# A change to a kernel

A Trainium2 kernel in raw Bass. Each change is traced through the code before it is run; then its result is given, and at the end why.

## The inputs

From the reference program:

~~~python
kernel_name = 'mk_gnn_resnorm_d1_gnn_r8_827ac8'
_drawn_inputs = setup_inputs
def setup_inputs(seed: int=0):
    np.random.seed(seed)
    _w = jnp.asarray
    def _rec_inputs():
        import jax
        import jax.numpy as jnp
        _gk = jax.random.key(seed)
        x = -0.000202 + 1 * jax.random.normal(jax.random.fold_in(_gk, 1), (12500, 64), jnp.float32)
        src = jax.random.randint(jax.random.fold_in(_gk, 2), (200000,), 0, 12500, jnp.int32)
        dst = jnp.minimum((12500 * jax.random.uniform(jax.random.fold_in(_gk, 3), (200000,)) ** 2.0).astype(jnp.int32), 99999)
        _o = jnp.argsort(dst, stable=True)
        src = src[_o]
        dst = dst[_o]
        edge_attr_41 = -0.000138925 + 0.999911 * jax.random.normal(jax.random.fold_in(_gk, 12), (200000, 41), jnp.float32)
        return (x, src, dst, edge_attr_41)
    x, src, dst, edge_attr_41 = _rec_inputs()
    def _L0_gnn_setup():
        import jax, jax.numpy as jnp
        import numpy as np
        N_NODES = 12500
        N_EDGES = 150000
        NODE_F = 64
        EDGE_F = 41
        EPS = 1e-05
        def _bn(x, gamma, beta):
            m = x.mean(axis=0)
            v = x.var(axis=0)
            return gamma * (x - m) * jax.lax.rsqrt(v + EPS) + beta
        key = jax.random.key(seed)
        ks = jax.random.split(key, 12)
        cat = 2 * NODE_F + EDGE_F
        return {'node_feats': jax.random.normal(ks[0], (N_NODES, NODE_F), dtype=jnp.float32), 'edge_feats': jax.random.normal(ks[1], (N_EDGES, EDGE_F), dtype=jnp.float32), 'src': jax.random.randint(ks[2], (N_EDGES,), 0, N_NODES, dtype=jnp.int32), 'dst': jax.random.randint(ks[3], (N_EDGES,), 0, N_NODES, dtype=jnp.int32), 'W1': jax.random.normal(ks[4], (NODE_F, cat), dtype=jnp.float32) / np.sqrt(cat), 'b1': jnp.zeros((NODE_F,), dtype=jnp.float32), 'W2': jax.random.normal(ks[5], (NODE_F, cat), dtype=jnp.float32) / np.sqrt(cat), 'b2': jnp.zeros((NODE_F,), dtype=jnp.float32), 'g1': jnp.ones((NODE_F,), dtype=jnp.float32), 'bt1': jnp.zeros((NODE_F,), dtype=jnp.float32), 'g2': jnp.ones((NODE_F,), dtype=jnp.float32), 'bt2': jnp.zeros((NODE_F,), dtype=jnp.float32), 'g3': jnp.ones((NODE_F,), dtype=jnp.float32), 'bt3': jnp.zeros((NODE_F,), dtype=jnp.float32)}
    _L0_gnn_all = _L0_gnn_setup()
    _L0_gnn_in = {k: v for k, v in _L0_gnn_all.items() if k in ('W1', 'b1', 'W2', 'b2', 'g1', 'bt1', 'g2', 'bt2', 'g3', 'bt3')}
    del _L0_gnn_all
    return {'x': x, 'src': src, 'dst': dst, 'edge_attr_41': edge_attr_41, 'L0_gnn_W1': _L0_gnn_in['W1'], 'L0_gnn_b1': _L0_gnn_in['b1'], 'L0_gnn_W2': _L0_gnn_in['W2'], 'L0_gnn_b2': _L0_gnn_in['b2'], 'L0_gnn_g1': _L0_gnn_in['g1'], 'L0_gnn_bt1': _L0_gnn_in['bt1'], 'L0_gnn_g2': _L0_gnn_in['g2'], 'L0_gnn_bt2': _L0_gnn_in['bt2'], 'L0_gnn_g3': _L0_gnn_in['g3'], 'L0_gnn_bt3': _L0_gnn_in['bt3']}
def setup_inputs(seed=0):
    import zlib
    import numpy as np
    out = dict(_drawn_inputs(seed))
    spreads = {'L0_gnn_b1': (0.0, 2.0),
     'L0_gnn_b2': (0.0, 0.1),
     'L0_gnn_g1': (1.0, 0.6),
     'L0_gnn_bt1': (0.0, 0.8),
     'L0_gnn_g2': (1.0, 0.6),
     'L0_gnn_bt2': (0.0, 2.0),
     'L0_gnn_g3': (1.0, 0.2),
     'L0_gnn_bt3': (0.0, 0.1)}
    factors = {}
    for name, (base, spread) in spreads.items():
        noise = np.random.default_rng([zlib.crc32(name.encode()), seed]).standard_normal(out[name].shape)
        drawn = base * np.exp(spread * noise) if base else spread * noise
        out[name] = jnp.asarray(drawn.astype(out[name].dtype))
    for name, factor in factors.items():
        out[name] = (out[name] * factor).astype(out[name].dtype)
    return out
~~~

## The kernel

This version passes the check below. Parts that the changes do not touch are left out, as marked.

~~~python
import numpy as np
import concourse.bass as bass
from concourse import mybir
from contextlib import ExitStack
F32 = mybir.dt.float32
I32 = mybir.dt.int32
ALU = mybir.AluOpType
ACT = mybir.ActivationFunctionType
AX = mybir.AxisListType
N_NODES, N_EDGES, F, EDGE_F = 12500, 200000, 64, 41
EPS = 1e-5
P = 128
HALF = 512
TILES = HALF // P
GROUPS = N_EDGES // (2 * HALF)
CHUNK = 3
CHUNKS = GROUPS // CHUNK
T_HALF = (N_EDGES - GROUPS * 2 * HALF) // 2
T_P = 80
T_TILES = T_HALF // T_P
# ... lines 21 to 25 left out
WIN = 84
# ... lines 27 to 38 left out
        self.half, self.tile, self.tiles = half, tile, half // tile
FULL, RAGGED = Halves(HALF, P), Halves(T_HALF, T_P)
def after(eng, sem, count):
    if isinstance(count, int) and count <= 0:
        return
    eng.wait_ge(sem, count)
def rounds(eng, total, slots, body):
    for s in range(slots):
        body(s, s, 0)
    turns = total // slots
# ... lines 49 to 55 left out
        self.c, self.slot, self.turn = c, slot, turn
        ragged = isinstance(c, int) and c == CHUNKS
        self.size, self.groups = (RAGGED, 1) if ragged else (FULL, CHUNK)
    def cols(self, buf):
        return buf[:] if self.size is FULL else buf[:, 0, 0:self.size.half]
def pipeline(eng, slots, lag, body):
# ... lines 62 to 68 left out
    turns = CHUNKS // slots
    for t in range(3 * slots):
        step(t, t % slots, t // slots)
    with eng.Fori(3, turns) as i:
        for s in range(slots):
            step(i * slots + s, s, i)
    for t in range(turns * slots, CHUNKS + 1 + lag):
        step(t, t % slots, t // slots)
def build(nc, xt, x_nodes, src_t, src_r, dst_t, dst_r, dst_h, dst_hr, e_main,
          x, w_dst, w_src, w_edges, norms, out):
    ctx = ExitStack()
    with ctx:
        def dram(name, shape, dt=F32):
            return nc.dram_tensor(name, shape, dt, kind="Internal").ap()
        q_table = dram("q_table", [N_PAD, F])
        p_table = dram("p_table", [N_PAD, F])
        dst_f = dram("dst_f", [1, N_EDGES])
        base_f = dram("base_f", [1, HALVES])
        base_i = dram("base_i", [1, HALVES], I32)
        reach = dram("reach", [1, HALVES])
        edge_mem = dram("edge_mem", [GROUPS, P, HALF])
        near_mem = dram("near_mem", [GROUPS, P, TILES * WIN])
        edge_mem_r = dram("edge_mem_r", [P, T_HALF])
        def keep(name, shape, dt=F32):
            return ctx.enter_context(nc.sbuf_tensor(name, shape, dt))
        def sem(name):
            return ctx.enter_context(nc.semaphore(name))
        def chunk_of(c):
            return edge_mem[bass.ds(c * CHUNK, CHUNK)].rearrange("k p w -> p k w")
        ident = keep("ident", [P, P])
        fold = keep("fold", [P, P])
        base_s = keep("base_s", [1, HALVES], I32)
        base_c = keep("base_c", [1, CHUNKS + 1, 8], I32)
        flag = keep("flag", [1, 1], I32)
        beyond = keep("beyond", [1, 1])
        flag3 = keep("flag3", [1, 1], I32)
        rel = keep("rel", [P, GROUPS, 2 * TILES])
        rel_r = keep("rel_r", [T_P, 2 * T_TILES])
        dst_tf = keep("dst_tf", [P, GROUPS, 2 * TILES])
        dst_rf = keep("dst_rf", [T_P, 2 * T_TILES])
# ... lines 109 to 116 left out
        C_SLOTS = 12
        chunks = ctx.enter_context(ExitStack())
        s_all = chunks.enter_context(nc.sbuf_tensor("s_all", [P, C_SLOTS, CHUNK, HALF], F32))
        s_in = [s_all[:, s] for s in range(C_SLOTS)]
# ... lines 121 to 125 left out
        MORE = len(READY) - EARLY
        early = [agg[:, n * CHUNK * HALF:(n + 1) * CHUNK * HALF].rearrange("p (k w) -> p k w", k=CHUNK) for n in range(EARLY)]
        stage = ExitStack()
        with stage:
            def sb(name, shape, dt=F32):
                return stage.enter_context(nc.sbuf_tensor(name, shape, dt))
            S = 4
# ... lines 133 to 139 stand in the diff
            hot = [into_pair[s // 2][0:WIN, s % 2] for s in range(S)]
            e_in = [into_pair[s][WIN:WIN + E_ROWS] for s in range(2)]
            q_in = [with_w[s][0:Q_ROWS] for s in range(S)]
            d_in = sb("d_in", [WIN, 2, 2, HALF])
            near_pair = [sb(f"near_one{s}", [P, 2, TILES, WIN]) for s in range(2)]
            base_all = sb("base_all", [P, HALVES])
            z_pair = [sb(f"z_sb{s}", [P, 2, HALF]) for s in range(2)]
            z_sb = [z_pair[s // 2][:, s % 2] for s in range(S)]
            with_w_all = sb("with_w_all", [P, F])
            qw_in = with_w_all[0:WIN]
            w_both = sb("w_both", [P, 2, P])
            w_q, w_rows = w_both[:, 0], w_both[:, 1]
            stats = sb("stats", [P, GROUPS + 1, 6])
            x_in = [agg[:, n * PAIRS * P:(n + 1) * PAIRS * P].rearrange("p (b w) -> p b w", b=PAIRS) for n in range(BLOCKS)]
            in_sums, in_slots = agg[:, BLOCKS * PAIRS * P:], s_all[:, 7:].rearrange("p s k w -> p (s k w)")
            wide = PAIRS * 2 * P
            both_out = [(in_sums if n < 3 else in_slots)[:, n % 3 * wide:(n % 3 + 1) * wide] if n < 6 else in_slots[:, 3 * wide:4 * wide] for n in range(BLOCKS)]
            both_out = [block.rearrange("p (b k w) -> p b k w", b=PAIRS, k=2) for block in both_out]
            dst_hi = s_all[0:D_ROWS, 0:2].rearrange("p s k w -> p (s k) w")[:, 0:D_HALVES].bitcast(I32)
            dst_hf = s_all[0:D_ROWS, 2:4].rearrange("p s k w -> p (s k) w")[:, 0:D_HALVES]
# ... lines 160 to 168 stand in the diff
            low_r = sb("low_r", [2, 3, 1])
            low_i = sb("low_i", [D_ROWS, D_HALVES], I32)
            low_ri = sb("low_ri", [2, 1], I32)
            reach_row = sb("reach_row", [1, HALVES])
            farthest = sb("farthest", [1, 1])
            iota_p = sb("iota_p", [P, 1])
            win_col = sb("win_col", [P, WINDOWS])
            z_ps = [stage.enter_context(nc.psum_tensor(f"z_ps{s}", [P, HALF], F32)) for s in range(2)]
            xg_ps = [stage.enter_context(nc.psum_tensor(f"xg_ps{s}", [P, HALF], F32)) for s in range(3)]
            node_ps = stage.enter_context(nc.psum_tensor("node_ps", [P, HALF], F32))
            node_col = node_ps[:, 0:HALVES]
            q_ps = [stage.enter_context(nc.psum_tensor(f"q_ps{s}", [P, 4, 2 * F], F32)) for s in range(2)]
            both_ps = [bank.rearrange("p (b k w) -> p b k w", b=2, k=2) for bank in
                       (q_ps[0][:].rearrange("p b w -> p (b w)"), q_ps[1][:].rearrange("p b w -> p (b w)"), z_ps[0][:], z_ps[1][:])]
            xg_ps.append(q_ps[0][:].rearrange("p b w -> p (b w)"))
# ... lines 184 to 193 left out
            dst_cast, lows, bases_out, bases_in, flag_set = (sem(n) for n in ("dst_cast", "lows", "bases_out", "bases_in", "flag_set"))
            made, masks, prep = sem("made"), sem("masks"), sem("prep")
            loaded = [sem(f"loaded{s}") for s in range(2)]
            d_loaded = sem("d_loaded")
            q_low, q_high = ([sem(f"{n}{s}") for s in range(S)] for n in ("q_low", "q_high"))
            gathered = [sem(f"gathered{s}") for s in range(S)]
            ahead = [sem(f"ahead{s}") for s in range(S)]
# ... lines 201 to 207 stand in the diff
            aggr, paired, rooted, bn1_steps = sem("aggr"), sem("paired"), sem("rooted"), sem("bn1_steps")
            R_SLOT, R_TURN = GROUPS % S, GROUPS // S
            FETCH_AT = (GROUPS // S * S - 32) // 2
            COUNTED = GROUPS // S * S - S
            summary = stats[:, COUNTED - 1, 3:6]
            late_stats = stats[:].rearrange("p g k -> p (g k)")[:, COUNTED * 6 - 3:]
            summed_up = sem("summed_up")
            def is_ahead(g):
                return isinstance(g, int) and S <= g < 2 * S
            blk = stage.enter_context(nc.Block())
            @blk.sync
            def _(sp):
# ... lines 220 to 226 left out
                sp.dma_start(dst_tri, dst_r).then_inc(tiles_in, 16)
                sp.wait_ge(dst_cast, 2)
# ... lines 229 to 240 left out
                def fetch_ahead(n):
                    c = READY[n] if n < EARLY else GATED[n - EARLY]
                    last = ((c + 1) * CHUNK - 1) // 2
# ... lines 244 to 250 left out
                def spread_dst(j):
                    after(sp, hot_ready, j * 2)
                    if isinstance(j, int) and j == PAIRS_OF - 1:
                        sp.dma_start(d_in[:, 0], dst_f[:, j * 4 * HALF:MAIN].rearrange("a (h w) -> a h w", h=2).partition_broadcast(WIN)
# ... lines 255 to 257 left out
                    else:
                        sp.dma_start(d_in[:].rearrange("p q h w -> p (q h w)"), dst_f[:, bass.ds(j * 4 * HALF, 4 * HALF)].partition_broadcast(WIN)
                                     ).then_inc(d_loaded, 16)
                def four_bases(i):
                    _, bases = nc.values_load_multi_w_load_instructions(
                        base_s[:, bass.ds(i * 2 * S, 2 * S)], engines=[mybir.EngineType.SP], min_val=0, max_val=N_PAD - WIN,
                        skip_runtime_bounds_check_because="the bases are clipped to this range where they are made")
                    return bases
                def load(j, s, bases, general):
                    if isinstance(j, int) and FETCH_AT <= j and 2 * (j - FETCH_AT) < EARLY + C_SLOTS:
# ... lines 268 to 270 left out
                    if not isinstance(j, int) or j >= 2:
                        store_near(j - 2, s)
                        sp.wait_ge(e_copied, j * 2 - 2)
                    elif j == 0:
                        sp.wait_ge(ones_set, 2)
                    sp.dma_start(e_in[s], e_main[bass.ds(j, 1)].rearrange("a r q h w -> (a r) q h w")).then_inc(loaded[s], 16)
                    if not general:
                        for q in range(2):
                            sp.dma_start(q_in[2 * s + q][:, 0, :], q_table[bass.ds(bases[4 * s + 2 * q], Q_ROWS), :]).then_inc(q_low[2 * s + q], 16)
                    if general:
                        for q in range(2):
                            with sp.Fori(0, WINDOWS) as w:
                                sp.wait_ge(win_used, (j * 2 + q) * WINDOWS + w + 1)
                                sp.dma_start(qw_in[:], q_table[bass.ds(w * WIN, WIN), :]).then_inc(win_loaded, 16)
                def all_groups(general):
                    if general:
# ... lines 287 to 309 left out
                    all_groups(False)
                with sp.Else():
                    all_groups(True)
                sp.nop()
            @blk.gpsimd
            def _(gp):
# ... lines 316 to 322 stand in the diff
                        for h in range(2):
                            place = h * size.tiles + t
                            which = lists[:, place:place + 1]
                            gp.indirect_dma_start(out=to[0:size.tile, t, h, :], out_offset=None, in_=table,
                                                  in_offset=bass.IndirectOffsetOnAxis(ap=which, axis=0)).then_inc(done, 16)
                for t in (ident, fold):
                    gp.memset(t[:], 0.0).then_inc(masks, 1)
                gp.iota(iota_row[:], [[1, WIN]], base=0, channel_multiplier=0, allow_small_or_imprecise_dtypes=True).then_inc(made, 1)
                gp.iota(iota_p[:], [[0, 1]], base=0, channel_multiplier=1, allow_small_or_imprecise_dtypes=True).then_inc(made, 1)
                gp.iota(win_col[:], [[WIN, WINDOWS]], base=0, channel_multiplier=1, allow_small_or_imprecise_dtypes=True).then_inc(made, 1)
                for n, (t, off) in enumerate(((ident, 0), (fold, 0), (fold, -F), (fold, F))):
                    gp.wait_ge(masks, 2 + n)
# ... lines 335 to 349 stand in the diff
                    pe.wait_ge(x_loaded[n], 16)
                    for i, part in enumerate(PARTS_OF_BLOCK):
                        after(pe, v_copied if i % 2 else p_copied, (n - 1) * 2 + i // 2 + 1)
# ... lines 353 to 358 stand in the diff
                pe.wait_ge(masks, 6)
                def window(to, s, w, which, height, first, last):
# ... lines 361 to 378 stand in the diff
                        window(to, s, w, lambda h: with_w_all, P, True, False).then_inc(win_used, 1)
                        with pe.Fori(1, WINDOWS - 1) as k:
                            pe.wait_ge(win_loaded, (g * WINDOWS + k + 1) * 16)
                            pe.wait_ge(win_hot, g * WINDOWS + k + 1)
                            window(to, s, w, lambda h: with_w_all, WIN, False, False).then_inc(win_used, 1)
                        pe.wait_ge(win_loaded, (g + 1) * WINDOWS * 16)
# ... lines 385 to 424 stand in the diff
                spread = pe.value_load(flag[:], min_val=0, max_val=1)
                with pe.If(spread < 1):
                    all_groups(False)
                with pe.Else():
                    pe.sem_inc(win_used, 1)
                    all_groups(True)
            @blk.scalar
            def _(act):
                act.dma_start(w_rows, w_src).then_inc(w_in2, 16)
                act.dma_start(src_idx_r[:], src_r).then_inc(w_in2, 16)
                act.dma_start(gb[:], norms).then_inc(w_in2, 16)
# ... lines 436 to 441 stand in the diff
                        part = PARTS_OF_BLOCK[i]
                        act.wait_ge(projected, n * B_PARTS + i + 1)
                        act.activation(both_out[n][:, part], both_ps[i][:, 0:part.stop - part.start], ACT.Copy).then_inc(p_copied, 1)
                    act.wait_ge(v_copied, 2 * n + 2)
# ... lines 446 to 457 stand in the diff
                    act.activation(z_sb[s][:, 0:size.half], z_ps[s % 2][:, 0:size.half], ACT.Copy).then_inc(e_copied, 1)
                def store_pair(j, s):
                    act.wait_ge(z_copied, j * 2 + 2)
                    act.dma_start(edge_mem[bass.ds(j * 2, 2)].rearrange("k p w -> p k w"), z_pair[s][:]).then_inc(z_stored[s], 16)
                def four_bases(i):
                    _, bases = nc.values_load_multi_w_load_instructions(
                        base_s[:, bass.ds(i * 2 * S, 2 * S)], engines=[mybir.EngineType.Activation], min_val=0, max_val=N_PAD - WIN,
                        skip_runtime_bounds_check_because="the bases are clipped to this range where they are made")
                    return bases
                def load_q(s, turn, bases):
                    after(act, q_high[s], 16 * turn)
                    act.dma_start(q_in[s][:, 1, :], q_table[bass.ds(bases[2 * s + 1], Q_ROWS), :]).then_inc(q_high[s], 16)
                def four(i):
# ... lines 471 to 478 stand in the diff
                            store_pair(i * 2 + s // 2 - 1, (s // 2 - 1) % 2)
                act.wait_ge(bases_in, 3 * 16)
                act.wait_ge(q_stored, 16 * BLOCKS)
                bases = four_bases(0)
                for s in range(S):
                    load_q(s, 0, bases)
                for i in range(R_TURN):
                    four(i)
                for g in range(R_TURN * S, GROUPS):
                    copy_z(g, g % S, R_TURN, FULL)
                    if g % 2 == 0:
                        store_pair(g // 2 - 1, (g // 2 - 1) % 2)
                act.wait_ge(z_copied, GROUPS)
                act.dma_start(edge_mem[GROUPS - 1], z_sb[(GROUPS - 1) % S]).then_inc(z_stored[R_SLOT // 2], 16)
                copy_z(GROUPS, R_SLOT, R_TURN, RAGGED)
                act.wait_ge(z_copied, GROUPS + 1)
                act.dma_start(edge_mem_r, z_sb[R_SLOT][:, 0:T_HALF]).then_inc(z_stored[R_SLOT // 2], 16)
                for s in range(S):
                    act.wait_ge(q_high[s], 16 * (R_TURN + 1))
                act.preload_act_table_set("sqrt_and_others")
                for s in range(2):
                    act.wait_ge(z_stored[s], 16 * ((PAIRS_OF - s + 1) // 2 + (s == R_SLOT // 2)))
# ... lines 501 to 504 left out
            def _(v):
# ... lines 506 to 508 left out
                v.tensor_copy(dst_hf, dst_hi).then_inc(dst_cast, 1)
                v.tensor_copy(dst_rrf[:], dst_ri[:]).then_inc(dst_cast, 1)
                v.wait_ge(dst_cast, 2)
# ... lines 512 to 522 left out
                v.sem_inc(lows, 1)
# ... lines 524 to 539 left out
                v.tensor_copy(dst_rf[:], dst_tri).then_inc(tiles_cast, 1)
                v.wait_ge(tiles_cast, 2)
                v.tensor_tensor(rel[:].rearrange("p g (h t) -> p g h t", h=2), dst_tf[:].rearrange("p g (h t) -> p g h t", h=2),
                                base_all[:, 0:2 * GROUPS].rearrange("p (g h a) -> p g h a", h=2, a=1).broadcast_to([P, GROUPS, 2, TILES]),
                                ALU.subtract).then_inc(places_made, 1)
                v.tensor_tensor(rel_r[:].rearrange("p (h t) -> p h t", h=2), dst_rf[:].rearrange("p (h t) -> p h t", h=2),
                                base_all[0:T_P, 2 * GROUPS:].rearrange("p (h a) -> p h a", a=1).broadcast_to([T_P, 2, T_TILES]),
# ... lines 547 to 549 left out
                def near_of(j, s, turn):
                    if isinstance(j, int) and j == PAIRS_OF - 1:
                        to, places, shape = near_pair[s][:, 0], rel[:, GROUPS - 1:GROUPS, 0:TILES], [P, TILES, WIN]
                        places = places.rearrange("p k (t a) -> p (k t) a", a=1)
                        row = iota_ps.rearrange("p (a n) -> p a n", a=1)
                    else:
                        to, places, shape = near_pair[s][:], rel[:, bass.ds(j * 2, 2), 0:TILES], [P, 2, TILES, WIN]
                        places = places.rearrange("p k (t a) -> p k t a", a=1)
                        row = iota_ps.rearrange("p (a b n) -> p a b n", a=1, b=1)
                    after(v, near_stored[s], 16 * turn)
                    v.tensor_tensor(to, row.broadcast_to(shape), places.broadcast_to(shape), ALU.is_equal).then_inc(near_made, 1)
                def make_hot(g, s, turn, size, general):
                    if s % 2 == 0:
                        v.wait_ge(d_loaded, 32 * turn + 16 * (s // 2) + (32 if isinstance(g, int) and g == GROUPS - 1 else 16))
                    if not general:
                        shape = [WIN, 2, size.half]
                        v.tensor_tensor(hot[s][:, :, 0:size.half], d_in[:, s % 2, :, 0:size.half],
                                        node_col[0:WIN, bass.ds(g * 2, 2)].rearrange("p (h a) -> p h a", a=1).broadcast_to(shape),
                                        ALU.is_equal).then_inc(hot_ready, 1)
                    else:
                        v.sem_inc(bumps, 1)
                        with v.Fori(0, WINDOWS) as k:
                            v.wait_ge(win_used, g * WINDOWS + k + 1)
                            for h in range(2):
                                hots = v.tensor_scalar(hot[s][:, h, 0:size.half], d_in[:, s % 2, h, 0:size.half],
                                                       win_col[0:WIN, bass.ds(k, 1)], None, ALU.is_equal)
                            hots.then_inc(win_hot, 1)
                        v.wait_ge(win_hot, g * WINDOWS + WINDOWS)
                        v.sem_inc(hot_ready, 1)
                def group(g, s, turn, size, general):
                    lead = 1 if general else 2
                    if isinstance(g, int) and g + lead == GROUPS:
                        make_hot(GROUPS, R_SLOT, R_TURN, RAGGED, general)
                    elif not isinstance(g, int) or g + lead < GROUPS:
# ... lines 584 to 593 stand in the diff
                    if s % 2 == 1 and size is FULL:
                        near_of(turn * 2 + s // 2, s // 2, turn)
                    elif isinstance(g, int) and g == GROUPS - 1:
                        near_of(PAIRS_OF - 1, s // 2, turn)
                def all_groups(general):
                    make_hot(0, 0, 0, FULL, general)
                    if not general:
                        make_hot(1, 1, 0, FULL, False)
                    for g in range(2 * S):
                        group(g, g % S, g // S, FULL, general)
                    with v.Fori(2, GROUPS // S - 1) as i:
                        for s in range(S):
                            group(i * S + s, s, i, FULL, general)
                    v.wait_ge(z_counted, COUNTED)
                    v.bn_aggr(tmp[:, 10:12], stats[:, 0:COUNTED, :]).then_inc(summed_up, 1)
                    v.wait_ge(summed_up, 1)
                    v.tensor_scalar(summary[:, 0:1], tmp[:, 10:11], 0.0, float(COUNTED * HALF), ALU.mult, ALU.add).then_inc(summed_up, 1)
                    v.tensor_copy(summary[:, 1:2], tmp[:, 10:11]).then_inc(summed_up, 1)
                    v.tensor_scalar(summary[:, 2:3], tmp[:, 11:12], float(COUNTED * HALF), None, ALU.mult).then_inc(summed_up, 1)
                    for g in range(COUNTED, GROUPS):
                        group(g, g % S, g // S, FULL, general)
                    group(GROUPS, R_SLOT, R_TURN, RAGGED, general)
                    v.wait_ge(summed_up, 4)
                    norm_coefficients(v, late_stats, z_counted, GROUPS + 1, gb[:, 0:1], gb[:, 1:2], bn1,
# ... lines 618 to 627 left out
        with stage:
            def sb(name, shape, dt=F32):
                return stage.enter_context(nc.sbuf_tensor(name, shape, dt))
            s_buf_r = sb("s_buf_r", [P, T_HALF])
            more_pair = [sb(f"more{n}", [P, 2 * CHUNK, HALF]) for n in range(MORE // 2)]
            more = [more_pair[n // 2][:, n % 2 * CHUNK:(n % 2 + 1) * CHUNK] for n in range(MORE)]
# ... lines 634 to 653 left out
            def _(sp):
                def load(n, c, s, turn):
                    if n < S:
                        return
                    after(sp, s_counted, FIRST + n - S + 1)
# ... lines 659 to 675 left out
            def _(act):
                for n in range(EARLY):
                    act.activation(early[n], early[n], ACT.Sigmoid, scale=bn1[:, 0:1], bias=bn1[:, 1:2]).then_inc(gated, 1)
                for n in range(MORE):
                    if n % 2 == 0:
                        act.wait_ge(more_loaded[n // 2], 16)
                    act.activation(more[n], more[n], ACT.Sigmoid, scale=bn1[:, 0:1], bias=bn1[:, 1:2]).then_inc(gated, 1)
# ... lines 683 to 692 left out
            def _(gp):
                gp.memset(ones_col[:], 1.0).then_inc(ones_set, 1)
                gp.tensor_copy(base_c[:, 0:CHUNKS, 0:2 * CHUNK], base_s[:, 0:2 * GROUPS].rearrange("a (c j) -> a c j", c=CHUNKS))
                gp.tensor_copy(base_c[:, CHUNKS, 0:2], base_s[:, 2 * GROUPS:])
                gp.wait_ge(s_counted, EARLY)
                gp.wait_ge(s_kept, 16 * EARLY)
# ... lines 699 to 739 left out
        with stage:
            def sb(name, shape, dt=F32):
                return stage.enter_context(nc.sbuf_tensor(name, shape, dt))
            H = 6
# ... lines 744 to 752 left out
            turn_ps = [stage.enter_context(nc.psum_tensor(f"turn_ps{s}", [P, CHUNK, TILES, P], F32)) for s in range(2)]
# ... lines 754 to 781 left out
            def _(sp):
                def step(back, general):
                    m = back(0)
                    if m and not here(m):
                        after(sp, h_ready, m.c - S + 1)
                        sp.dma_start(m.cols(s_in[m.slot]), chunk_of(m.c) if m.size is FULL else edge_mem_r).then_inc(z_loaded[m.slot], 16)
                    m = back(S)
                    if m and m.size is FULL and not general:
                        after(sp, summed, (m.c - 1) * CHUNK)
                        sp.dma_start(near_by_half[m.slot % 2][:, :, 0].rearrange("p k t n -> p k (t n)"),
                                     near_mem[bass.ds(m.c * CHUNK, CHUNK)].rearrange("k p w -> p k w")).then_inc(near_loaded[m.slot % 2], 16)
                by_path(sp, S, step)
            @blk.scalar
            def _(act):
                def gate(m):
                    act.wait_ge(z_loaded[m.slot], 16 * m.turn + 16 * loads_so_far[m.slot])
                    act.activation(m.cols(s_in[m.slot]), m.cols(s_in[m.slot]), ACT.Sigmoid, scale=bn1[:, 0:1], bias=bn1[:, 1:2]).then_inc(gated, 1)
                def raise_chunk(m, general):
                    if not ready(m):
                        act.wait_ge(gated, GATED.index(m.c) + 1)
                    elif not here(m):
                        act.wait_ge(z_loaded[m.slot], 16 * m.turn + 16 * loads_so_far[m.slot])
                    after(act, h_turned, (m.c - H + 1) * CHUNK)
                    act.activation(m.cols(h_buf[m.slot % H]), m.cols(s_in[m.slot]), ACT.Exp, scale=bn2[:, 0:1], bias=bn2[:, 1:2]).then_inc(raised, 1)
# ... lines 806 to 809 left out
                def log_chunk(m, general):
                    act.wait_ge(capped if general else raised, m.c + 1)
                    act.activation(m.cols(h_buf[m.slot % H]), m.cols(h_buf[m.slot % H]), ACT.Ln, bias=1.0).then_inc(logged, 1)
# ... lines 813 to 831 left out
            def _(gp):
                gp.iota(win_start[:], [[WIN, WINDOWS]], base=0, channel_multiplier=0, allow_small_or_imprecise_dtypes=True).then_inc(cleared, 1)
                def step(back, general):
                    if m := back(1):
                        gp.wait_ge(maxed if general else logged, m.c + 1)
                        gp.tensor_tensor(m.cols(h_buf[m.slot % H]), m.cols(h_buf[m.slot % H]), m.cols(s_in[m.slot]), ALU.mult).then_inc(h_ready, 1)
                by_path(gp, 1, step)
            @blk.tensor
            def _(pe):
                def window_sums(m, k, hots):
                    n = m.size
                    for t in range(n.tiles):
                        for h in range(2):
                            mm = pe.matmul(sum_of(k, h), h_rows[m.slot % 2][0:n.tile, k, t, h * F:(h + 1) * F],
                                           hots[0:n.tile, h * n.tiles + t, :], start=(t == 0), stop=(t == n.tiles - 1))
                    return mm
                def step(back, general):
                    if m := back(2):
                        pe.wait_ge(h_ready, m.c + 1)
                        after(pe, rows_ready, m.c - 1)
                        for k in range(m.groups):
                            for t in range(m.size.tiles):
                                mm = pe.transpose(turn_ps[m.slot % 2][0:m.size.tile, k, t, :], h_buf[m.slot % H][:, k, t * m.size.tile:(t + 1) * m.size.tile], ident[:])
                            mm.then_inc(h_turned, 1)
                    if m := back(3):
                        if not general:
                            pe.wait_ge(near_ready, m.c + 1)
                            if m.size is FULL:
                                pe.wait_ge(near_loaded[m.slot % 2], 16 * (m.turn * (S // 2) + m.slot // 2 + 1))
                        pe.wait_ge(rows_ready, m.c + 1)
                        for k in range(m.groups):
                            g = m.c * CHUNK + k
                            if not general:
# ... lines 865 to 867 left out
                                window_sums(m, k, near[m.slot % 2][:, 2 * TILES * k:2 * TILES * (k + 1)]).then_inc(summed, 1)
                            else:
                                pe.sem_inc(bumps, 1)
# ... lines 871 to 874 left out
                                pe.sem_inc(summed, 1)
                by_path(pe, 3, step)
            @blk.vector
            def _(v):
                def equal(hots, places):
                    shape = list(hots.shape)
                    n = len(shape) - 2
                    row, at = iota_ps[0:shape[0], :], places
                    row = row.rearrange("p (a n) -> p a n", a=1) if n == 1 else row.rearrange("p (a b n) -> p a b n", a=1, b=1)
                    at = at.rearrange("p (j a) -> p j a", a=1) if n == 1 else at.rearrange("p k (j a) -> p k j a", a=1)
# ... lines 885 to 892 left out
                def copy_rows(m):
                    if m:
                        v.wait_ge(h_turned, m.c * CHUNK + m.groups)
                        after(v, summed, (m.c - 1) * CHUNK)
                        if m.size is FULL:
                            v.tensor_copy(h_rows[m.slot % 2][:], turn_ps[m.slot % 2][:]).then_inc(rows_ready, 1)
                        else:
                            v.tensor_copy(h_rows[m.slot % 2][0:T_P, 0, 0:T_TILES], turn_ps[m.slot % 2][0:T_P, 0, 0:T_TILES]).then_inc(rows_ready, 1)
                def add_chunk(m, bases):
                    if m:
                        v.wait_ge(summed, m.c * CHUNK + m.groups)
# ... lines 904 to 914 left out
                def all_plain():
# ... lines 916 to 918 left out
                    for t in range(CHUNKS + 3):
                        sums, soon, rows = chunk(t - 2), chunk(t - 1), chunk(t)
                        add_chunk(sums, bases)
                        if m := rows:
                            after(v, summed, (m.c - 1) * CHUNK)
                            if m.size is RAGGED:
                                equal(near[m.slot % 2][0:T_P, 0:2 * T_TILES, :], rel_r[:]).then_inc(near_ready, 1)
                            else:
                                equal(near_by_half[m.slot % 2][:, :, 1], rel[:, m.c * CHUNK:(m.c + 1) * CHUNK, TILES:]).then_inc(near_ready, 1)
                        copy_rows(rows)
                        bases = bases_of(soon) if soon else None
                def step_general(back):
                    if m := back(1):
                        v.wait_ge(logged, m.c + 1)
                        v.wait_ge(lined, m.c + 1)
                        v.tensor_tensor(m.cols(h_buf[m.slot % H]), m.cols(h_buf[m.slot % H]), m.cols(lin), ALU.max).then_inc(maxed, 1)
                    copy_rows(back(2))
                    if m := back(3):
                        part = win_rel[0:m.size.tile, 0:2 * m.size.tiles]
                        for k in range(m.groups):
                            g = m.c * CHUNK + k
                            with v.Fori(0, WINDOWS) as w:
# ... lines 941 to 944 left out
                                equal(near_w[0:m.size.tile, 0:2 * m.size.tiles, :], part).then_inc(win_near, 1)
# ... lines 946 to 948 left out
                    if m := back(0):
                        v.wait_ge(raised, m.c + 1)
                        v.tensor_scalar(m.cols(h_buf[m.slot % H]), m.cols(h_buf[m.slot % H]), EXP_CAP, None, ALU.min).then_inc(capped, 1)
# ... lines 952 to 957 left out
                with v.Else():
                    v.sem_inc(win_added, 1)
# ... lines 960 to 963 left out
        with stage:
            def sb(name, shape, dt=F32):
                return stage.enter_context(nc.sbuf_tensor(name, shape, dt))
# ... lines 967 to 987 left out
            y_ps = [stage.enter_context(nc.psum_tensor(f"y_ps{s}", [P, 512], F32)) for s in range(S)]
# ... lines 989 to 1009 left out
            def _(gp):
                gp.memset(eps[:], EPS).then_inc(averages, 1)
                gp.memset(average[:], 0.0).then_inc(averages, 1)
                gp.wait_ge(averages, 2)
                for h in range(2):
                    lanes = slice(h * F, (h + 1) * F)
                    gp.memset(average[lanes, lanes], 1.0 / F).then_inc(averages, 1)
                gp.wait_ge(averages, 4)
                gp.tensor_tensor(centre[:], ident[:], average[:], ALU.subtract).then_inc(centres, 1)
                gp.wait_ge(centres, 1)
                gp.tensor_tensor(centre_x[:], centre[:], centre[:], ALU.add).then_inc(centres, 1)
                def finish(n):
                    if n % 2 == 1:
                        return
                    gp.wait_ge(divided, n + 1)
                    gp.wait_ge(refined, n + 1)
                    gp.tensor_tensor(y[:, PARTS[n]], y[:, PARTS[n]], refine[n % V][:, 0:width(n)], ALU.mult).then_inc(normed[0], 1)
                for n in range(N):
                    part = inv_dev[n % S][:, 0:width(n)]
                    gp.wait_ge(inverted, n + 1)
                    if n >= V:
                        gp.wait_ge(normed[(n - V) % 2], (n - V) // 2 + 1)
                    gp.tensor_tensor(refine[n % V][:, 0:width(n)], part, part, ALU.mult).then_inc(inv_squared, 1)
# ... lines 1033 to 1036 left out
            def _(pe):
                for n in range(N):
                    after(pe, f_counted, n - S + 1)
                    after(pe, f_copied, n - S + 1)
                    for h in range(2):
                        mm = pe.matmul(y_ps[n % S][h * F:(h + 1) * F, 0:width(n)], fold[:, 0:F],
                                       agg[:, h * N_HALF + PARTS[n].start:h * N_HALF + PARTS[n].stop], start=True, stop=True)
                    mm.then_inc(folded, 1)
# ... lines 1045 to 1067 left out
            def _(act):
                for n in range(N):
                    act.wait_ge(folded, n + 1)
                    act.wait_ge(f_counted, n + 1)
                    act.activation(total[:, PARTS[n]], y_ps[n % S][:, 0:width(n)], ACT.Copy).then_inc(f_copied, 1)
# ... lines 1073 to 1127 left out
def norm_coefficients(v, stats, counted, count, gamma, beta, coef, tmp, pair, aggr, paired, rooted, steps):
# ... lines 1129 to 1135 left out
    v.sem_inc(aggr, 1)
# ... lines 1137 to 1141 left out
    v.sem_inc(aggr, 1)
    v.wait_ge(paired, 2)
    step(v.tensor_scalar(tmp[:, 6:7], pair[:, 1:2], 0.5, EPS, ALU.mult, ALU.add))
    v.sem_inc(aggr, 1)
# ... lines 1146 to 1196 left out
~~~

## The check

Each version is built for the chip and then run in the instruction-level simulator with its race detector on. The run must end, and the outputs must be finite and agree with the reference within bounds. A version can fail by a data race, a semaphore race, a deadlock, NaN or inf, wrong values, a read of memory that it has not written, or a refusal by the build. The simulator fills memory that was never written with NaN and refuses most reads of bytes that still belong to an earlier tile.

## Change 1, to the kernel above

~~~diff
--- before.py
+++ after.py
@@ -133,7 +133,6 @@
             src_idx = sb("src_idx", [P, GROUPS, 2 * TILES], I32)
             src_idx_r = sb("src_idx_r", [T_P, 2 * T_TILES], I32)
             rows = [sb(f"rows{s}", [P, TILES, 2, F]) for s in range(S)]
-            xg = [s_all[:, 2 * s + 1, 2] for s in range(2)]
             into_pair = [sb(f"into_z{s}", [P, 2, 2, HALF]) for s in range(2)]
             into_z = [into_pair[s // 2][:, s % 2] for s in range(S)]
             with_w = [sb(f"with_w{s}", [P, 2, F]) for s in range(S)]
@@ -160,9 +159,14 @@
             n_places = GROUPS * 2 * TILES
             dst_ti = s_all[:, 4:6].rearrange("p s k w -> p (s k w)")[:, 0:n_places].bitcast(I32).rearrange("p (g j) -> p g j", g=GROUPS)
             more = s_all[:, 4:7].rearrange("p s k w -> p (s k w)")
-            rows_ahead = [more[:, at:at + TILES * 2 * F].rearrange("p (t h f) -> p t h f", t=TILES, h=2)
-                          for at in (n_places, n_places + HALF, 2 * CHUNK * HALF + P, 2 * CHUNK * HALF + P + HALF)]
-            dst_tri = s_all[0:T_P, 6, 0, 0:2 * T_TILES].bitcast(I32)
+            dst_tri = more[0:T_P, n_places:n_places + 2 * T_TILES].bitcast(I32)
+            beside = [more[:, at:at + HALF] for at in range(n_places + 8, n_places + 8 + 5 * HALF, HALF)]
+            rows_ahead = [slot.rearrange("p (t h f) -> p t h f", t=TILES, h=2) for slot in beside[0:S]]
+            X_GROUPS = 2 * S
+            xg = [s_all[:, g // CHUNK, g % CHUNK] for g in range(6)] + [s_all[:, 3, 2], beside[S]]
+            TURN_AFTER_BLOCK = {1: (0,), 2: (1,), 3: (2,), 4: (3,), 6: (4, 5)}
+            TURN_BEFORE_Z = {0: 6, 2: 7, 4: 8, 5: 9, 6: 10, 7: 11, 9: 12, 10: 13, 11: 14, 13: 15, 14: 16, 16: 17, 17: 18}
+            TURNED_BEFORE = 1 + max(TURN_BEFORE_Z.values())
             dst_ri = sb("dst_ri", [2, 1, T_HALF], I32)
             dst_rrf = sb("dst_rrf", [2, 1, T_HALF])
             low = sb("low", [D_ROWS, 3, D_HALVES])
@@ -201,7 +205,7 @@
             z_stored = [sem(f"z_stored{s}") for s in range(2)]
             turned, xg_ready, hot_ready = (
                 sem(n) for n in ("turned", "xg_ready", "hot_ready"))
-            z_ready, z_copied, z_counted = sem("z_ready"), sem("z_copied"), sem("z_counted")
+            z_copied, z_counted = sem("z_copied"), sem("z_counted")
             e_ready, e_copied = sem("e_ready"), sem("e_copied")
             z_ahead = sem("z_ahead")
             win_loaded, win_hot, win_used = sem("win_loaded"), sem("win_hot"), sem("win_used")
@@ -316,7 +320,7 @@
                 def gather(g, size, table):
                     s = g % S
                     if g >= 2 * S:
-                        gp.wait_ge(z_ready, g - (2 * S if g < 3 * S else S) + 1)
+                        gp.wait_ge(turned, g - (2 * S if g < 3 * S else S) + 1)
                     to, done = (rows_ahead[s], ahead[s]) if is_ahead(g) else (rows[s], gathered[s])
                     lists = src_idx[:, g, :] if size is FULL else src_idx_r[:]
                     for t in range(size.tiles):
@@ -335,15 +339,38 @@
                     gp.affine_select(out=t[:], in_=t[:], compare_op=ALU.not_equal, fill=1.0, base=off,
                                      pattern=[[-1, P]], channel_multiplier=1).then_inc(masks, 1)
                 gp.wait_ge(src_in, 16)
-                for g in range(S):
+                for g in range(X_GROUPS):
                     gather(g, FULL, x)
                 gp.wait_ge(p_stored, 16 * BLOCKS)
-                for g in range(S, GROUPS):
+                for g in range(X_GROUPS, GROUPS):
                     gather(g, FULL, p_table)
                 gp.wait_ge(w_in2, (4 + S) * 16)
                 gather(GROUPS, RAGGED, p_table)
             @blk.tensor
             def _(pe):
+                def turn_x(g):
+                    if g < S:
+                        pe.wait_ge(gathered[g], 2 * TILES * 16)
+                    else:
+                        pe.wait_ge(ahead[g - S], 2 * TILES * 16)
+                    if g == 0:
+                        pe.wait_ge(masks, 6)
+                    after(pe, xg_ready, g - 2)
+                    for t in range(TILES):
+                        mm = pe.transpose(xg_ps[g % 3][:, t * P:(t + 1) * P],
+                                          (rows_ahead if g >= S else rows)[g % S][:, t, :, :].rearrange("p h f -> p (h f)"), ident[:])
+                    mm.then_inc(turned, 1)
+                def turn(g, s, turns, size):
+                    lists = turns - (0 if isinstance(g, int) and g < S else 1)
+                    pe.wait_ge(gathered[s], lists * 2 * TILES * 16 + 2 * size.tiles * 16)
+                    if isinstance(g, int) and g < X_GROUPS + S:
+                        pe.wait_ge(xg_ready, X_GROUPS)
+                    else:
+                        pe.wait_ge(z_copied, g - S + 1)
+                    for t in range(size.tiles):
+                        mm = pe.transpose(xg_ps[s][:, t * size.tile:(t + 1) * size.tile],
+                                          rows[s][0:size.tile, t, :, :].rearrange("p h f -> p (h f)"), ident[0:size.tile, 0:size.tile])
+                    mm.then_inc(turned, 1)
                 pe.wait_ge(w_in, 16)
                 pe.wait_ge(w_in2, (4 + S) * 16)
                 for n in range(BLOCKS):
@@ -353,6 +380,8 @@
                         for b in range(part.start, part.stop):
                             mm = pe.matmul(both_ps[i][:, b - part.start], x_in[n][:, b, :], w_both[:], start=True, stop=True)
                         mm.then_inc(projected, 1)
+                    for g in TURN_AFTER_BLOCK.get(n, ()):
+                        turn_x(g)
                 pe.wait_ge(v_copied, 2 * BLOCKS)
                 pe.wait_ge(p_copied, 2 * BLOCKS)
                 pe.wait_ge(made, 3)
@@ -361,18 +390,18 @@
                     for h in range(2):
                         mm = pe.matmul(to[h * F:(h + 1) * F, 0:w], which(h)[0:height], into_z[s][0:height, h, 0:w], start=first, stop=last)
                     return mm
-                def group(g, s, turn, size, general):
+                def z_of(g, s, turns, size, general):
                     w = size.half
                     to = z_ps[s % 2]
-                    alone = not (isinstance(g, int) and g < S)
+                    alone = not (isinstance(g, int) and g < X_GROUPS)
                     after(pe, e_copied, g - 1)
                     if s % 2 == 0:
-                        pe.wait_ge(loaded[s // 2], 16 * turn + 16)
+                        pe.wait_ge(loaded[s // 2], 16 * turns + 16)
                     if not general:
-                        pe.wait_ge(q_low[s], 16 * turn + 16)
-                        pe.wait_ge(q_high[s], 16 * turn + 16)
+                        pe.wait_ge(q_low[s], 16 * turns + 16)
+                        pe.wait_ge(q_high[s], 16 * turns + 16)
                         pe.wait_ge(hot_ready, g + 1)
-                        window(to, s, w, lambda h: with_w[s][:, h, :], P, True, alone).then_inc(e_ready, 1)
+                        window(to, s, w, lambda h: with_w[s][:, h, :], P, True, alone).then_inc(e_ready if alone else win_used, 1)
                     else:
                         pe.wait_ge(win_loaded, (g * WINDOWS + 1) * 16)
                         pe.wait_ge(win_hot, g * WINDOWS + 1)
@@ -385,40 +414,36 @@
                         pe.wait_ge(win_hot, (g + 1) * WINDOWS)
                         window(to, s, w, lambda h: with_w_all, WIN, False, alone).then_inc(win_used, 1)
                         pe.wait_ge(win_used, (g + 1) * WINDOWS + 1)
-                        pe.sem_inc(e_ready, 1)
-                    if is_ahead(g):
-                        pe.wait_ge(ahead[s], 2 * TILES * 16)
-                    else:
-                        lists = turn - (0 if isinstance(g, int) and g < S else 1)
-                        pe.wait_ge(gathered[s], lists * 2 * TILES * 16 + 2 * size.tiles * 16)
-                    def edges(t):
-                        return (rows_ahead if is_ahead(g) else rows)[s][0:size.tile, t, :, :].rearrange("p h f -> p (h f)")
-                    eye = ident[0:size.tile, 0:size.tile]
-                    if isinstance(g, int) and g < S:
-                        after(pe, xg_ready, g - 1)
-                        for t in range(size.tiles):
-                            mm = pe.transpose(xg_ps[s][:, t * size.tile:(t + 1) * size.tile], edges(t), eye)
-                        mm.then_inc(turned, 1)
+                        if alone:
+                            pe.sem_inc(e_ready, 1)
+                    if not alone:
                         pe.wait_ge(xg_ready, g + 1)
-                        mm = pe.matmul(to[:, 0:w], w_rows, xg[s % 2][:, 0:w], start=False, stop=True)
-                    else:
-                        after(pe, z_copied, g - S + 1)
-                        for t in range(size.tiles):
-                            mm = pe.transpose(xg_ps[s][:, t * size.tile:(t + 1) * size.tile], edges(t), eye)
-                    mm.then_inc(z_ready, 1)
+                        pe.matmul(to[:, 0:w], w_rows, xg[g][:, 0:w], start=False, stop=True).then_inc(e_ready, 1)
                 def all_groups(general):
                     if general:
-                        for g in range(2 * S):
-                            group(g, g % S, g // S, FULL, True)
+                        for g in range(X_GROUPS):
+                            if TURN_BEFORE_Z.get(g, X_GROUPS) < X_GROUPS:
+                                turn_x(TURN_BEFORE_Z[g])
+                            z_of(g, g % S, g // S, FULL, True)
                         with pe.Fori(2, R_TURN) as i:
                             for s in range(S):
-                                group(i * S + s, s, i, FULL, True)
+                                z_of(i * S + s, s, i, FULL, True)
+                                turn(i * S + s, s, i, FULL)
                         for g in range(R_TURN * S, GROUPS):
-                            group(g, g % S, R_TURN, FULL, True)
+                            z_of(g, g % S, R_TURN, FULL, True)
+                            turn(g, g % S, R_TURN, FULL)
                     else:
                         for g in range(GROUPS):
-                            group(g, g % S, g // S, FULL, False)
-                    group(GROUPS, R_SLOT, R_TURN, RAGGED, general)
+                            soon = TURN_BEFORE_Z.get(g)
+                            if soon is not None and soon < X_GROUPS:
+                                turn_x(soon)
+                            elif soon is not None:
+                                turn(soon, soon % S, soon // S, FULL)
+                            z_of(g, g % S, g // S, FULL, False)
+                            if g >= TURNED_BEFORE:
+                                turn(g, g % S, g // S, FULL)
+                    z_of(GROUPS, R_SLOT, R_TURN, RAGGED, general)
+                    turn(GROUPS, R_SLOT, R_TURN, RAGGED)
                     pe.wait_ge(z_copied, GROUPS + 1)
                     pair_sums(pe, fold, tmp, pair, aggr, paired)
                 pe.wait_ge(flag_set, 1)
@@ -436,6 +461,11 @@
                 for s in range(S):
                     act.dma_start(with_w[s][Q_ROWS:], w_edges).then_inc(w_in2, 16)
                 act.dma_start(with_w_all[WIN:], w_edges[WIN - Q_ROWS:, 0, :]).then_inc(w_in2, 16)
+                def copy_x(g):
+                    act.wait_ge(turned, g + 1)
+                    if g == 0:
+                        act.wait_ge(dst_cast, 2)
+                    act.activation(xg[g], xg_ps[g % 3][:], ACT.Copy).then_inc(xg_ready, 1)
                 q_view, p_view = (table.rearrange("(p n b h) f -> n p b (h f)", p=P, b=PAIRS, h=2) for table in (q_table, p_table))
                 for n in range(BLOCKS):
                     for i in (0, 2):
@@ -446,12 +476,10 @@
                     act.wait_ge(p_copied, 2 * n + 2)
                     act.dma_start(q_view[n], both_out[n][:, :, 0]).then_inc(q_stored, 16)
                     act.dma_start(p_view[n], both_out[n][:, :, 1]).then_inc(p_stored, 16)
-                def copy_rows(g, s, size):
-                    act.wait_ge(turned, g + 1)
-                    after(act, z_ready, g - 1)
-                    act.activation(xg[s % 2][:, 0:size.half], xg_ps[s][:, 0:size.half], ACT.Copy).then_inc(xg_ready, 1)
+                    for g in TURN_AFTER_BLOCK.get(n, ()):
+                        copy_x(g)
                 def copy_z(g, s, turn, size):
-                    act.wait_ge(z_ready if isinstance(g, int) and g < S else e_ready, g + 1)
+                    act.wait_ge(e_ready, g + 1)
                     after(act, z_counted, g - S + 1)
                     if s % 2 == 0:
                         after(act, z_stored[s // 2], 16 * turn)
@@ -471,8 +499,8 @@
                     bases = four_bases(i + 1)
                     for s in range(S):
                         g = i * S + s
-                        if isinstance(i, int) and i == 0:
-                            copy_rows(g, s, FULL)
+                        if TURN_BEFORE_Z.get(g, X_GROUPS) < X_GROUPS:
+                            copy_x(TURN_BEFORE_Z[g])
                         copy_z(g, s, i, FULL)
                         load_q(s, i + 1, bases)
                         if s % 2 == 0 and not (isinstance(i, int) and g < 2):
@@ -584,10 +612,10 @@
                         make_hot(g + lead, (s + lead) % S, turn + (s + lead) // S, FULL, general)
                     v.wait_ge(e_copied, g + 1)
                     z, part = z_sb[s][:, 0:size.half], slice(0, size.half)
-                    if isinstance(g, int) and g < S:
+                    if isinstance(g, int) and g < X_GROUPS:
                         v.sem_inc(z_copied, 1)
                     else:
-                        v.wait_ge(z_ready, g + 1)
+                        v.wait_ge(turned, g + 1)
                         v.tensor_tensor(z, z, xg_ps[s][:, part], ALU.add).then_inc(z_copied, 1)
                     v.wait_ge(z_copied, g + 1)
                     v.bn_stats(stats[:, bass.ds(g, 1), :].rearrange("p a k -> p (a k)"), z_sb[s][:, 0:size.half]).then_inc(z_counted, 1)
~~~

### Trace

1. The diff, hunk by hunk.
 - `xg`: two buffers in `s_all` become eight. The new tables are `TURN_AFTER_BLOCK`, `TURN_BEFORE_Z` and `TURNED_BEFORE` (19).
 - `rows_ahead`, `dst_tri` and `beside` get new columns of `more` (`s_all` slots 4 to 6).
 - Semaphore `z_ready` is gone. `turned` now counts every transposed group.
 - gpsimd: eight groups gather from `x` instead of four, and reuse waits on `turned`.
 - PE: `turn_x`, `turn` and `z_of` replace `group`. They touch `xg_ps`, `z_ps`, `win_used`, `e_ready`.
 - ACT: `copy_x` replaces `copy_rows`, and `copy_z` always waits on `e_ready`.
 - Vector: groups 0 to 7 only bump `z_copied`. Later ones wait on `turned`.

2. Layout. GROUPS = 200000 // 1024 = 195, so R_TURN = 48 and R_SLOT = 3. `n_places` = 195 * 8 = 1560. `more` holds 3 * 1536 = 4608 columns. `dst_ti` takes 0 to 1560 and `dst_tri` takes 1560 to 1564 (T_TILES = 2). `beside` starts at 1568 and its five slots end at 1568 + 2560 = 4128. All are disjoint and inside. `both_out` starts at slot 7, so no block output meets them.

3. `xg[0]` to `xg[5]` are the six rows of slots 0 and 1. `dst_hi` holds its first D_HALVES rows. Can ACT overwrite it before the cast? `copy_x(0)` has `act.wait_ge(dst_cast, 2)`, and both `dst_cast` increments are on the Vector casts that read `dst_hi` and `dst_ri`. ACT runs in order, so later copies follow. The constant D_HALVES is left out. 390 full halves over at most 128 rows and at most 6 columns admit 78 by 5 or 65 by 6. The old `xg` used row 5 of slots 1 and 3, which fits 5. `xg[6]` = `s_all[:, 3, 2]` is then past `dst_hf`, and is the old second buffer. Even with 6, `copy_x(6)` stands after `act.wait_ge(bases_in, 3 * 16)`. The old use of the same bytes was no later than that point in the ACT stream. `xg[7]` is `beside[4]`, columns 3616 to 4128, used by nobody else.

4. Gathers. g = 0 to 3 go to `rows`, 4 to 7 to `rows_ahead`, all from `x`. That data is an input, and only `src_in` is needed. g = 8 waits `turned` >= 1, the transposition of group 0 out of `rows[0]`; g = 11 waits 4. g = 12 waits 9, the transposition of group 8. g = 194 waits 191. The ragged one, 195, waits 192, so group 191 has left slot 3. Each wait covers the previous owner.

5. `turn_x` during the projection blocks. `both_out` names n up to 6, so BLOCKS is 7 and key 6 fires. Order: groups 0, 1, 2, 3 after blocks 1, 2, 3, 4, and 4 and 5 after block 6. The first waits on `masks` >= 6 for `ident`; gpsimd makes the masks before it gathers, so this is no cycle. `after(pe, xg_ready, g - 2)`: g = 3 waits 1 (bank 0 read by copy 0), g = 5 waits 3, g = 6 waits 4, g = 7 waits 5. That is always the copy of g - 3, the last user of `xg_ps[g % 3]`. The banks of `both_ps` are `q_ps` and `z_ps`, distinct from `xg_ps[0..2]`.

6. Can PE and ACT block each other here? ACT does block n's copies, waits `v_copied`, issues the stores, then `copy_x`. PE's turn after block 6 needs `xg_ready` 2 and 3, supplied after blocks 2 and 3. Nothing ACT does in block n waits on a later PE block. This closes.

7. Plain path order on PE. z0 is preceded by `turn_x(6)` and z2 by `turn_x(7)`. On ACT `copy_x(6)` precedes `copy_z(0)` and `copy_x(7)` precedes `copy_z(2)`. `z_of(0)` does not need copy 6. `turn_x(7)` needs `xg_ready` 5, which was given in block 6. Before z4 comes `turn(8)`, waiting `xg_ready` 8: ACT reaches copy 7 after `copy_z(1)`, whose z1 is already issued. Fine.

8. Then 9, 10, 11 before z5, z6, z7; 12, 13, 14 before z9, z10, z11; 15, 16 before z13, z14; 17, 18 before z16, z17; 19 onward after their own z. The sequence 8 to 18 has no gap, so `turned` means "groups up to g". The waits: `turn(12)` needs `z_copied` 9, that is group 8, and z8 and `turn(8)` are issued. `turn(14)` before z11 needs 11, group 10, issued. `turn(15)` before z13 needs 12, `turn(16)` 13 with z12 issued, `turn(17)` 14, `turn(18)` 15, `turn(19)` 16. No forward wait appears. Their gathers need `turned` g - 3, which is earlier too.

9. `gathered` counts. `turn(8)`: s = 0, turns = 2, lists = 1, waits 128 + 128 = 256; slot 0 has had groups 0 and 8. `turn(12)`: lists 2, waits 384. Ragged: slot 3, turns 48, lists 47, waits 47 * 128 + 64; slot 3 held group 3 and turns 2 to 47, which is 47 lists. `ahead[s]` gets one list, 128, matched by `turn_x`.

10. Banks of later turns. Slots 0 to 2 were read by ACT for x groups; `xg_ready` 8 covers all of them. Slot 3 is `q_ps[0]`, the block bank; `pe.wait_ge(p_copied, 2 * BLOCKS)` and its Vector twin precede. From 12 on `z_copied` g - 3 covers the Vector read of group g - 4. The Trainium skill's PSUM page makes two engines on one bank and quadrant an error; each pair here is separated by a wait.

11. Sums in `z_ps`. For g < 8 the window is written with `start=True, stop=False` on both halves, then `w_rows` times `xg[g]` is added with `start=False` over all 128 partitions and 512 columns. Nothing starts a group in that bank between. `pe.wait_ge(xg_ready, g + 1)` covers the read of `xg[g]`. `e_ready` comes from this matmul for g < 8 and from the window later, so `copy_z` waiting g + 1 sees a complete value. Reuse by g + 2 waits `e_copied` g + 1. The page on the Tensor engine says matmuls complete in program order, so `e_ready` also covers the window.

12. The plain window for g < 8 now increments `win_used`. Does anyone wait on it there? All printed waits on `win_used` lie in general branches, and the extra `pe.sem_inc(win_used, 1)` is only in `Else`. The plain counts are harmless.

13. General path. Groups 0 to 7 are `z_of` with `turn_x(6)` before 0 and `turn_x(7)` before 2. The loop starts at i = 2, g = 8: `alone` is true, `turn` takes the expression branch and waits `z_copied` >= 5. PE has already waited `xg_ready` 8 in `z_of(7)`, so the banks are free. `e_ready` gets one count per group either way.

14. Vector. The first loop runs over range(8) with plain integers, so the `X_GROUPS` test catches exactly 0 to 7; the `Fori` starts at 8. Values: groups 4 to 7 formerly added the gathered `p_table` rows; now `w_rows` times x is accumulated, the same product as for groups 0 to 3. No term is lost or doubled.

15. Later reuse of `s_all` by `fetch_ahead` begins no earlier than j = FETCH_AT = 80, groups 160 and on. Its lines are partly left out, but the `xg` and `rows_ahead` readers end by group 7, far inside the stored chain that precedes those fetches. No printed line still uses `z_ready`. SBUF does not grow.

16. Weighing. No step found a fault. The riskiest new access is the ACT write of `xg[0]` over `dst_hi`, closed by `act.wait_ge(dst_cast, 2)`. The early turns are next, closed by the counts of step 8. The forecast is a pass, with residual doubt over scratch uses of `s_all` or `xg_ps` in omitted lines.

Verdict before the run: it passes the check (chance of passing: 88 in 100).

### Result

The version passed the check. It also gave the right result on a Trainium2 chip.

## Why change 1 passed

A near version deadlocked:

~~~text
DeadlockException: Deadlock detected!
simulate(): machine quiescent with 13 timeline(s) still parked — deadlock:
  Core 0: PE waits for DVE, DVE waits for ACT, ACT waits for PE.
  The program has branches, so an instruction said to be still to come may never run.
  Core 0: PE is stuck at I-8662 (Matmult, kernel.py:370): z_copied (Sem157) is 4 and must be >= 5. DVE I-14715 (EventSemaphore, just before kernel.py:620) would add 1, but DVE is stuck at it; 35 more instructions would add to it.
[cut]
~~~

From that version to this one:

~~~diff
--- before.py
+++ after.py
@@ -366,5 +366,6 @@
                     if isinstance(g, int) and g < X_GROUPS + S:
                         pe.wait_ge(xg_ready, X_GROUPS)
-                    after(pe, z_copied, g - S + 1)
+                    else:
+                        pe.wait_ge(z_copied, g - S + 1)
                     for t in range(size.tiles):
                         mm = pe.transpose(xg_ps[s][:, t * size.tile:(t + 1) * size.tile],
~~~

The easiest place to break is `turn(8)`, which the plain path issues before `z_of(4)` because `TURN_BEFORE_Z` maps 4 to 8. With S = 4, a wait on `g - S + 1` would ask for `z_copied` 5, so group 4 would have to be finished. Its vector bump follows `v.wait_ge(e_copied, g + 1)`, ACT's copy needs `e_ready` 5, and PE gives that only in `z_of(4)`, behind the wait. The near version's message shows this ring: PE stuck with `z_copied` at 4, needing 5, DVE waiting for ACT, ACT for PE.

The `else:` keeps groups 8 to 11 in the plain path off that wait, leaving `pe.wait_ge(xg_ready, X_GROUPS)`. That is enough. Groups 0 to 7 only do `v.sem_inc(z_copied, 1)`, so Vector has not read those banks. ACT read `xg_ps[0]` to `xg_ps[2]`, and `xg_ready` 8 covers all eight copies. Slot 3 is `q_ps[0]`, whose block readers PE waited for through `p_copied`. From group 12 Vector does read the bank being reused, and `z_copied` g - 3 then names group g - 4, whose z was already issued.

The deciding rule comes from the code: an in-order stream may not wait on a result that needs its own later instruction. The message confirms it.

The trace in hindsight. The forecast was right. Steps 7, 8 and 10 decided it: step 7 gave `turn(8)` only the `xg_ready` wait, step 8 found no forward wait, and step 10 closed the banks.

Step 3 is false in "The old use of the same bytes was no later than that point in the ACT stream". The old `xg[1]` was first written by `copy_rows(1)`, inside `four(0)` after `copy_z(0)`, which is later than `copy_x(6)`.

Step 3 also rested on the left-out D_HALVES, step 5 on the left-out BLOCKS, and step 15 on partly left-out fetch lines. The passing run settles these doubts for the simulator, and the chip run gave the right result.

To carry over. When a transpose is moved ahead of an earlier group's matmul on the same in-order engine, compute each slot-reuse wait for the first hoisted groups: with the waits before it, it must cover the bank's real last reader, and it must not name a group whose matmul is issued later.
